# A change to a kernel

A Trainium2 kernel in raw Bass. Each change is traced through the code before it is run; then its result is given, and at the end why.

## The inputs

From the reference program:

~~~python
kernel_name = 'mk_conv_preact_d2_conv_nchw256_r2_909901'
_drawn_inputs = setup_inputs
def setup_inputs(seed: int=0):
    np.random.seed(seed)
    _w = jnp.asarray
    def _rec_inputs():
        import jax
        import jax.numpy as jnp
        _gk = jax.random.key(seed)
        x = -0.000125 + 0.9999 * jax.random.normal(jax.random.fold_in(_gk, 1), (2, 128, 128, 128), jnp.float32)
        return x
    x = _rec_inputs()
    def _L0_conv_setup():
        import jax, jax.numpy as jnp
        import numpy as np
        DIM = 128
        NUM_HEADS = 16
        WS = 8
        key = jax.random.key(seed)
        ks = jax.random.split(key, 6)
        B, C, H, W = (2, DIM, 128, 128)
        std = 1.0 / np.sqrt(C)
        x = jax.random.normal(ks[0], (B, C, H, W), dtype=jnp.float32)
        ac_w = jax.random.normal(ks[1], (C,), dtype=jnp.float32) * std
        ac_b = jax.random.normal(ks[2], (C,), dtype=jnp.float32) * 0.01
        qkv_w = jax.random.normal(ks[3], (3 * C, C), dtype=jnp.float32) * std
        proj_w = jax.random.normal(ks[4], (C, C), dtype=jnp.float32) * std
        proj_b = jax.random.normal(ks[5], (C,), dtype=jnp.float32) * 0.01
        return {'x': x, 'ac_w': ac_w, 'ac_b': ac_b, 'qkv_w': qkv_w, 'proj_w': proj_w, 'proj_b': proj_b}
    _L0_conv_all = _L0_conv_setup()
    _L0_conv_in = {k: v for k, v in _L0_conv_all.items() if k in ('ac_w', 'ac_b', 'qkv_w', 'proj_w', 'proj_b')}
    del _L0_conv_all
    def _L1_conv_setup():
        import jax, jax.numpy as jnp
        import numpy as np
        key = jax.random.key(seed)
        k1, k2, k3 = jax.random.split(key, 3)
        B, C, H, Wd = (16, 128, 56, 56)
        inp = jax.random.normal(k1, (B, C, H, Wd), dtype=jnp.float32)
        W = jax.random.normal(k2, (C, C, 3, 3), dtype=jnp.float32) / np.sqrt(C * 9)
        bias = jax.random.uniform(k3, (C, 1, 1), dtype=jnp.float32)
        return {'inp': inp, 'W': W, 'bias': bias}
    _L1_conv_all = _L1_conv_setup()
    _L1_conv_in = {k: v for k, v in _L1_conv_all.items() if k in ('W', 'bias')}
    del _L1_conv_all
    return {'x': x, 'L0_conv_ac_w': _L0_conv_in['ac_w'], 'L0_conv_ac_b': _L0_conv_in['ac_b'], 'L0_conv_qkv_w': _L0_conv_in['qkv_w'], 'L0_conv_proj_w': _L0_conv_in['proj_w'], 'L0_conv_proj_b': _L0_conv_in['proj_b'], 'L1_conv_W': _L1_conv_in['W'], 'L1_conv_bias': _L1_conv_in['bias']}
def setup_inputs(seed=0):
    import zlib
    import numpy as np
    out = dict(_drawn_inputs(seed))
    spreads = {}
    factors = {'L0_conv_ac_b': 40.345, 'L0_conv_proj_b': 5.661}
    for name, (base, spread) in spreads.items():
        noise = np.random.default_rng([zlib.crc32(name.encode()), seed]).standard_normal(out[name].shape)
        drawn = base * np.exp(spread * noise) if base else spread * noise
        out[name] = jnp.asarray(drawn.astype(out[name].dtype))
    for name, factor in factors.items():
        out[name] = (out[name] * factor).astype(out[name].dtype)
    return out
~~~

## The kernel

This version passes the check below. Parts that the changes do not touch are left out, as marked.

~~~python
from contextlib import ExitStack
import concourse.bass as bass
from concourse import mybir
F32 = mybir.dt.float32
F16 = mybir.dt.float16
ALU = mybir.AluOpType
ACT = mybir.ActivationFunctionType
AX = mybir.AxisListType
P = 128
BATCH = 2
C = 128
SIDE = 128
PIX = SIDE * SIDE
HEADS, HD, WS = 16, 8, 8
WIN = WS * WS
GROUPS, GC = 32, 4
EPS = 1e-5
UW = 8
UT = UW * WIN
UCOL = UW * WS
ACROSS = SIDE // UCOL
UNITS = PIX // UT
HR, HG, HJ = 2, 4, 2
PAIRS = UW // 2
PARTS = 3
ROWS = HJ * HD * PARTS
HROWS = HD * PARTS
HP = HEADS // 2
# ... lines 29 to 36 stand in the diff
CONV_SCALE = 256.0
TINY = 1e-12
CROWS = 8
CUNITS = SIDE // CROWS
HALO = CROWS + 2
# ... lines 42 to 44 left out
ROW_TAPS = 3
MATS = PLANES * ROW_TAPS
LOADS = 8
AHEAD = 4
def build(nc, x, ac_w, ac_b, qkv_w, proj_w, proj_b, conv_w, conv_b, out):
    stackd = nc.dram_tensor("stack_scratch", [BUFS, 2, P, PARTS, UT], F16, kind="Internal").ap()
    ctx = ExitStack()
    with ctx:
# ... lines 53 to 62 stand in the diff
        w_hi = sb("w_hi", [P, 3, P], F16)
        w_lo = sb("w_lo", [P, 3, P], F16)
        pw = sb("pw", [P, P])
        c_hi = sb("c_hi", [P, MATS, P], F16)
        c_lo = sb("c_lo", [P, MATS, P], F16)
        adds = sb("adds", [P, HJ, VC])
# ... lines 69 to 71 left out
        st = sb("st", [P, UNITS, 6])
        sc = sb("sc", [P, 24])
        cf = sb("cf", [P, 12])
# ... lines 75 to 77 left out
        m_pair = sb("m_pair", [PAIRS * HEADS, 2, P], F16)
# ... lines 79 to 81 left out
        aff = part(0, 512)
        gpre = part(512, 512)
        g32 = part(1024, 512)
        qk = part(1536, 1024).bitcast(F16).rearrange("p (s t) -> p s t", s=4)
        probs = part(2560, 2 * 1024).rearrange("p (s t) -> p s t", s=2)
        guess = [part(4608 + HALF * h, HALF) for h in range(2)]
        o_n = part(5120, 512)
# ... lines 89 to 104 left out
        ps = ctx.enter_context(nc.psum_tensor("ps", [P, 8, 512], F32))
        S_B, ST_B, PV_B, GA, GB = 0, 2, 4, 6, 7
        M_B = PV_B + 1
        NORM = 0
        names = {}
        def sem(name, per=1):
            s = ctx.enter_context(nc.semaphore(name))
            names[name] = (s, per)
            return s
        aff_done = sem("aff_done"); gpre_done = sem("gpre_done"); g32_done = sem("g32_done")
        g_hi_done = sem("g_hi_done"); g_lo_done = sem("g_lo_done")
        q_done = sem("q_done"); k_done = sem("k_done"); v_done = sem("v_done")
        q_hi_done = sem("q_hi_done"); q_lo_done = sem("q_lo_done")
# ... lines 118 to 125 stand in the diff
        st_done = sem("st_done", 4); exp_done = sem("exp_done", 4); pv_done = sem("pv_done", 4)
        ln_done = sem("ln_done", 2); guess_done = sem("guess_done", 2)
        scaled_out = sem("scaled_out", 2); near_out = sem("near_out", 2); less_done = sem("less_done", 2); o_done = sem("o_done", 2)
        proj_done = sem("proj_done"); res_done = sem("res_done"); x1_done = sem("x1_done")
        bn_done = sem("bn_done")
        cx_done = sem("cx_done"); even_planes = sem("even_planes", 2); odd_planes = sem("odd_planes", 2)
        x_hi_done = sem("x_hi_done", PLANES); x_lo_done = sem("x_lo_done", PLANES)
        conv_done = sem("conv_done", PLANES); m0_out = sem("m0_out"); m1_out = sem("m1_out"); m2_out = sem("m2_out", 2)
# ... lines 134 to 137 left out
        pool_set = sem("pool_set"); pe_step = sem("pe_step"); act_step = sem("act_step")
# ... lines 139 to 145 left out
        def after(eng, s, unit, k=None):
            name = next(n for n, (h, _) in names.items() if h is s)
            per = names[name][1]
            eng.wait_ge(s, unit * per + (AHEAD * per + (per if k is None else k)))
            if eng is nc.sync:
                settle(eng)
        def settle(eng):
            eng.sem_inc(settled, 1)
# ... lines 154 to 173 stand in the diff
            with eng.Fori(0, (CUNITS - 4) // 2) as t:
                one(t * 2 + 2, 0, False, False)
                one(t * 2 + 3, 1, False, False)
            for t in range(CUNITS - 2, CUNITS):
                one(t, t % 2, False, t == CUNITS - 1)
        def peeled(i, k):
            return isinstance(i, int) and i == k
# ... lines 181 to 186 left out
        def v_heads(e):
            rows = slice(64 * e, 64 * e + 64)
            return ps[rows, GA, :].rearrange("p (a j d) -> p a j d", j=HJ, d=HD)
        def v_columns(e, buf):
            return v_ext[64 * e:64 * e + 64, buf, :, :, :, HD * e:HD * e + HD].rearrange("p w a j d -> p (w a) j d")
        A_SLOPE, A_OFF, A_MEAN, C_SLOPE, C_OFF = 0, 1, 2, 3, 4
        S_QKV, S_CONV, R_QKV, R_CONV, R_EXP, R_RES, R_MINUS = 0, 1, 2, 3, 4, 5, 6
        @block.sync
        def _(sp):
            sp.dma_start(raw_qkv, qkv_w.rearrange("(t d) c -> d t c", t=3)).then_inc(w_in, 16)
            for c in range(2):
                sp.dma_start(raw_proj.rearrange("o (a j c d) -> o a j c d", j=HJ, c=2, d=HD)[:, :, :, c, :],
                             proj_w.rearrange("o (a c j d) -> o a c j d", c=2, j=HJ, d=HD)[:, :, c, :, :]).then_inc(w_in, 16)
            sp.dma_start(raw_conv, conv_w.rearrange("o i h w -> o i (h w)")).then_inc(w_in, 16)
            for i, v in enumerate((ac_w, ac_b, proj_b)):
                sp.dma_start(vecs[:, i:i + 1], v.rearrange("(c a) -> c a", a=1)).then_inc(w_in, 16)
            sp.dma_start(vecs[:, 3:4], conv_b.rearrange("c a b -> c (a b)")).then_inc(w_in, 16)
# ... lines 204 to 258 stand in the diff
                    after(sp, cadd_done, n)
                    after(sp, out_done, n - 1)
                    sp.dma_start(out[b, :, bass.ds(t * CROWS, CROWS), :], c_out[par][:, :, :]).then_inc(out_done, 16)
                def conv_one(t, par, top, bottom):
                    n = t + b * CUNITS
                    def refill(s, event):
                        sp.dma_start(img[:, bass.ds(s * CROWS, CROWS), :],
                                     x[b + 1, :, bass.ds(s * CROWS, CROWS), :]).then_inc(event, 16)
# ... lines 267 to 282 left out
        def _(pool):
# ... lines 284 to 291 left out
            pool.wait_ge(pool_set, 4)
            g.affine_select(out=ident[:, :], in_=ident[:, :], compare_op=ALU.not_equal, fill=1.0,
                            base=0, pattern=[[-1, P]], channel_multiplier=1).then_inc(pool_set, 1)
            pool.wait_ge(pool_set, 5)
            sv = share[:, :].rearrange("p (a c) -> p a c", c=GC)
            g.affine_select(out=sv, in_=sv, compare_op=ALU.is_ge, fill=0.0,
                            base=0, pattern=[[-GC, GROUPS], [0, GC]], channel_multiplier=1).then_inc(pool_set, 1)
            pool.wait_ge(pool_set, 6)
# ... lines 300 to 322 stand in the diff
                        after(pool, near_out, d, h + 1)
                        after(pool, proj_done, d - 1)
                        settle(pool)
                        g.tensor_scalar(near[h], near[h], -2.0, None, ALU.add).then_inc(less_done, 1)
# ... lines 327 to 343 stand in the diff
                iterations(pool, b, one, late=last_unit if b else None)
                def residual(t, n, par, strip=None):
                    after(pool, m3_out, n)
                    after(pool, m2_out, n)
                    x1 = img[:, bass.ds(t * CROWS, CROWS), :] if strip is None else strip[:, :, :]
                    g.tensor_tensor(c_out[par][:, :, :], c_out[par][:, :, :], x1, ALU.add).then_inc(cadd_done, 1)
# ... lines 350 to 379 left out
        def _(act):
# ... lines 381 to 388 left out
            a.copy(w_hi[:, :, :], ps[:, 0, 0:3 * P].rearrange("p (t d) -> p t d", t=3)).then_inc(act_step, 1)
            act.wait_ge(pe_step, 4)
            a.copy(pw[:, :], ps[:, 1, 0:P]).then_inc(act_step, 1)
            for j in range(MATS // 4):
                act.wait_ge(pe_step, 5 + j)
                a.copy(c_hi[:, 4 * j:4 * j + 4, :], ps[:, 2 + j, :].rearrange("p (t d) -> p t d", d=P)).then_inc(act_step, 1)
# ... lines 395 to 401 stand in the diff
                        after(act, pv_done, d, p - 1)
                        a.activation(probs[:, p % 2, :], ps[:, ST_B:ST_B + 2, :].rearrange("p w t -> p (w t)"), ACT.Exp,
                                     scale=ws[:, R_EXP:R_EXP + 1]).then_inc(exp_done, 1)
                    def guesses(d, h):
                        after(act, pv_done, d, 2 * h + 2)
                        after(act, scaled_out, d - 1, h + 1)
                        after(act, near_out, d - 1, h + 1)
# ... lines 409 to 466 stand in the diff
                    after(act, out_done, n - 2)
                    a.activation(outputs(c_out[par], 1), ps[:, PLANES * par + 1, :], ACT.Identity,
                                 scale=ws[:, R_CONV:R_CONV + 1], bias=vecs[:, 3:4]).then_inc(m1_out, 1)
                def conv_one(t, par, top, bottom):
# ... lines 471 to 497 left out
        def _(dve):
# ... lines 499 to 563 left out
            for b in range(BATCH):
                gm, r, t0, t1 = norm(2 * b)
                link(v.tensor_tensor(t0, r, vecs[:, 0:1], ALU.mult))
                link(v.tensor_tensor(t1, t0, gm, ALU.mult))
                link(v.tensor_tensor(sc[:, 9:10], vecs[:, 1:2], t1, ALU.subtract))
                link(v.tensor_tensor(cf[:, A_SLOPE:A_SLOPE + 1], t0, r, ALU.mult))
# ... lines 570 to 617 stand in the diff
                        v.scalar_tensor_tensor(out=gpre.rearrange("p (r c) -> p r c", r=WS),
                                               in0=img[:, bass.ds(row, WS), bass.ds(col, UCOL)],
# ... lines 620 to 632 stand in the diff
                link(v.tensor_copy(cf[:, C_SLOPE:C_SLOPE + 1], r))
                link(v.tensor_tensor(t0, gm, r, ALU.mult))
                v.tensor_scalar(cf[:, C_OFF:C_OFF + 1], t0, -1.0, None, ALU.mult).then_inc(coef_ready, 1)
                dve.wait_ge(coef_ready, 2 * b + 2)
# ... lines 637 to 642 left out
                def outputs_of(n, par, steps=(0, 1, 2, 3)):
                    for step in steps:
                        m, to, old, col, event = sums_of[step]
# ... lines 646 to 708 left out
        def _(pe):
# ... lines 710 to 722 left out
            for q in range(MATS):
                i, k = divmod(q, ROW_TAPS)
                src = mixed[:, i - 1, k, :] if i in (1, 2) else raw_conv[:, :, 3 * k + (0 if i == 0 else 2)]
                mm = t_.transpose(ps[:, 2 + q // 4, (q % 4) * P:(q % 4 + 1) * P], src, ident[:, :])
                if q % 4 == 3:
                    mm.then_inc(pe_step, 1)
            def norm_mean(k):
                pe.wait_ge(aggr_done, k + 1)
                t_.matmul(ps[:, NORM, 0:1], share[:, :], sc[:, 0:1], start=True, stop=True).then_inc(gmean_done, 1)
            def norm_variance(k):
                pe.wait_ge(dev_done, k + 1)
                t_.matmul(ps[:, NORM, 1:2], share[:, :], sc[:, 3:4], start=True, stop=True).then_inc(gvar_done, 1)
            def three(o, lhs_hi, lhs_lo, rhs_hi, rhs_lo, first=True, last=True):
                t_.matmul(o, lhs_hi, rhs_hi, start=first, stop=False)
                t_.matmul(o, lhs_lo, rhs_hi, start=False, stop=False)
                return t_.matmul(o, lhs_hi, rhs_lo, start=False, stop=last)
# ... lines 739 to 752 stand in the diff
                            l_hi, l_lo = g_hi[:, mb, tok], g_lo[:, mb, tok]
                            for k, (lhs, rhs) in enumerate(((l_hi, r_hi), (l_lo, r_hi), (l_hi, r_lo))):
                                for e in range(2):
# ... lines 756 to 772 stand in the diff
                        settle(pe)
                        for w in range(2):
                            tok = slice((2 * p + w) * WIN, (2 * p + w + 1) * WIN)
                            for g in range(HG):
                                h, c = g // 2, g % 2
                                for r in range(HR):
# ... lines 779 to 789 stand in the diff
                            after(pe, v_out, d)
# ... lines 791 to 797 stand in the diff
                            at = (p % 2) * P + w * WIN
                            for j in range(HJ):
                                for k, col in strips:
                                    col += 256 * w + WIN * j
                                    t_.matmul(ps[32 * k:32 * k + 32, PV_B + p // 2, at:at + WIN],
                                              v_pair(md, 2 * p + w, k)[:, 2 * HD * j:2 * HD * j + VC], probs[:, p % 2, col:col + WIN],
                                              start=(j == 0), stop=(j == HJ - 1))
                        at = HALF + (p % 2) * P
                        for j in range(HJ):
                            for k, col in strips:
                                both = probs[:, p % 2, :].rearrange("p (x q) -> p x q", q=256)
                                col = col % 256 + WIN * j
                                mm = t_.matmul(ps[32 * k:32 * k + 32, PV_B + p // 2, at:at + P],
# ... lines 811 to 872 stand in the diff
                def conv_one(t, par, top, bottom):
                    n = t + b * CUNITS
                    for i in range(PLANES):
                        bank = PLANES * par + i
                        after(pe, x_lo_done, n, i + 1)
                        after(pe, (m0_out, m1_out, m2_out, m3_out)[i], n - 2)
                        for k in range(ROW_TAPS):
                            q = i * ROW_TAPS + k
                            mm = three(ps[:, bank, :], c_hi[:, q, :], c_lo[:, q, :],
                                       x_hi[:, i, k:k + CROWS, :], x_lo[:, i, k:k + CROWS, :],
                                       first=(k == 0), last=(k == ROW_TAPS - 1))
# ... lines 884 to 908 left out
~~~

## The check

Each version is built for the chip and then run in the instruction-level simulator with its race detector on. The run must end, and the outputs must be finite and agree with the reference within bounds. A version can fail by a data race, a semaphore race, a deadlock, NaN or inf, wrong values, a read of memory that it has not written, or a refusal by the build. The simulator fills memory that was never written with NaN and refuses most reads of bytes that still belong to an earlier tile.

## Change 1, to the kernel above

~~~diff
--- before.py
+++ after.py
@@ -29,8 +29,7 @@
 VC = 4 * HD
 HALF = 256
 BUFS = 3
-TWO = 2
-TURN = 6
+FIRST = 4
 G_MAX = 6.0
 PAIR_MAX = 4096.0
 QKV_SCALE = PAIR_MAX / (G_MAX * C)
@@ -53,10 +52,8 @@
         def sb(name, shape, dt=F32):
             return ctx.enter_context(nc.sbuf_tensor(name, shape, dt))
         img = sb("img", [P, SIDE, SIDE])
-        q_pl = sb("q_pl", [P, TWO, HG, UT], F16)
-        k_bd = sb("k_bd", [P, TWO, HG, HJ, UT], F16)
-        k_pl = sb("k_pl", [P, TWO, HG, UT], F16)
-        q_bd = sb("q_bd", [P, TWO, HG, HJ, UT], F16)
+        k_pl = sb("k_pl", [P, BUFS, HG, UT], F16)
+        q_bd = sb("q_bd", [P, BUFS, HG, HJ, UT], F16)
         v_ext = sb("v_ext", [P, BUFS, UW, HP // HJ, HJ, VC])
         g_hi = sb("g_hi", [P, BUFS, UT], F16)
         g_lo = sb("g_lo", [P, BUFS, UT], F16)
@@ -118,8 +115,7 @@
         k_hi_done = sem("k_hi_done"); k_lo_done = sem("k_lo_done")
         v_out = sem("v_out", 2)
         q_sent = sem("q_sent", 32); k_sent = sem("k_sent", 32)
-        qc_in = sem("qc_in", 32); kc_in = sem("kc_in", 64)
-        qd_in = sem("qd_in", 64); kd_in = sem("kd_in", 32)
+        q_in = sem("q_in", 64); k_in = sem("k_in", 32)
         s_done = sem("s_done", 4); max_done = sem("max_done", 4)
         mt_done = sem("mt_done"); m_hi_done = sem("m_hi_done"); m_lo_done = sem("m_lo_done")
         m_in = sem("m_in", 64)
@@ -154,20 +150,18 @@
         def pixels(u):
             return (u // ACROSS) * WS, (u % ACROSS) * UCOL
         block = ctx.enter_context(nc.Block())
-        def iterations(eng, b, one, late=None):
-            def active(i):
-                return {s for s, lead in (("G", 4), ("H", 3), ("B", 2), ("C", 1), ("D", 0), ("E", -1), ("R", -2))
-                        if 0 <= i + lead < UNITS}
-            first, turns = 2, (UNITS - 6) // TURN
-            for i in range(-4, first):
-                if i == -2 and late:
+        def iterations(eng, b, one, late=None, at=1 - FIRST):
+            def live_at(i):
+                return lambda lead: 0 <= i + lead < UNITS
+            for i in range(-FIRST, FIRST):
+                if i == at and late:
                     late()
-                one(i, i % TURN, active(i))
-            with eng.Fori(0, turns) as t:
-                for k in range(TURN):
-                    one(t * TURN + (first + k), (first + k) % TURN, active(first))
-            for i in range(first + turns * TURN, UNITS + 2):
-                one(i, i % TURN, active(i))
+                one(i, i % BUFS, live_at(i))
+            with eng.Fori(0, (UNITS - 2 * FIRST) // BUFS) as t:
+                for k in range(BUFS):
+                    one(t * BUFS + (FIRST + k), (FIRST + k) % BUFS, live_at(FIRST))
+            for i in range(UNITS - FIRST, UNITS + FIRST):
+                one(i, i % BUFS, live_at(i))
         def conv_units(eng, b, one):
             one(0, 0, True, False)
             one(1, 1, False, False)
@@ -204,55 +198,42 @@
             rows = SIDE // LOADS
             for i in range(LOADS):
                 sp.dma_start(img[:, rows * i:rows * i + rows, :], x[0, :, rows * i:rows * i + rows, :]).then_inc(x_in[i], 16)
-            sp.wait_ge(pool_set, 10)
+            sp.wait_ge(pool_set, 9)
             for b in range(BATCH):
-                def one(i, m, on):
+                def one(i, m, live):
                     n = i + b * UNITS
-                    def write(d, which):
-                        lo, hi, sent = ((q_lo_done, q_hi_done, q_sent), (k_lo_done, k_hi_done, k_sent))[which]
-                        after(sp, lo, d)
-                        after(sp, hi, d)
-                        to = stackd[(m + 2) % BUFS, which]
+                    def write(which, lo, hi, sent):
+                        after(sp, lo, n + 3)
+                        after(sp, hi, n + 3)
+                        to = stackd[m, which]
                         sp.dma_start(to[:, 0:2, :], qk[:, 2 * which:2 * which + 2, :]).then_inc(sent, 16)
                         sp.dma_start(to[:, 2, :], qk[:, 1 + which, :]).then_inc(sent, 16)
-                    def plain(to, src, event):
-                        rows = src.rearrange("(r g a) s t -> r (a s) g t", r=HR, g=HG)
+                    if live(1):
+                        mb = (m + 1) % BUFS
+                        after(sp, m_hi_done, n + 1)
+                        after(sp, m_lo_done, n + 1)
+                        after(sp, st_done, n + 1 - BUFS)
                         for r in range(HR):
-                            sp.dma_start(to[64 * r:64 * r + ROWS, :, :], rows[r]).then_inc(event, 16)
-                    def spread(to, src, event):
-                        rows = src.rearrange("(r g j d) s t -> r j (d s) g t", r=HR, g=HG, j=HJ)
+                            for k in range(2):
+                                at = 64 * r + ROWS + k
+                                sp.dma_start(q_bd[at:at + 1, mb, :, :, :].rearrange("o g j (p t) -> o (g j p) t", p=PAIRS),
+                                             m_pair[32 * r:32 * r + 32, k, :]).then_inc(m_in, 16)
+                    if live(3):
+                        after(sp, q_in, n + 2)
+                        after(sp, k_in, n + 2)
+                        write(0, q_lo_done, q_hi_done, q_sent)
+                        write(1, k_lo_done, k_hi_done, k_sent)
+                        after(sp, st_done, n + 3 - BUFS)
+                        after(sp, q_sent, n + 3)
+                        q_rows = stackd[m, 0].rearrange("(r g j d) s t -> r j (d s) g t", r=HR, g=HG, j=HJ)
                         for r in range(HR):
                             for j in range(HJ):
                                 at = 64 * r + HROWS * j
-                                sp.dma_start(to[at:at + HROWS, :, j, :], rows[r, j]).then_inc(event, 16)
-                    if "D" in on:
-                        after(sp, m_hi_done, n)
-                        after(sp, m_lo_done, n)
-                        after(sp, st_done, n - TWO)
+                                sp.dma_start(q_bd[at:at + HROWS, m, :, j, :], q_rows[r, j]).then_inc(q_in, 16)
+                        after(sp, k_sent, n + 3)
+                        k_rows = stackd[m, 1].rearrange("(r g a) s t -> r (a s) g t", r=HR, g=HG)
                         for r in range(HR):
-                            for k in range(2):
-                                at = 64 * r + ROWS + k
-                                sp.dma_start(q_bd[at:at + 1, m % TWO, :, :, :].rearrange("o g j (p t) -> o (g j p) t", p=PAIRS),
-                                             m_pair[32 * r:32 * r + 32, k, :]).then_inc(m_in, 16)
-                    if "B" in on:
-                        after(sp, qd_in, n)
-                        after(sp, kd_in, n)
-                        write(n + 2, 1)
-                        write(n + 2, 0)
-                        after(sp, kc_in, n + 1)
-                        after(sp, qc_in, n + 1)
-                        after(sp, k_sent, n + 2)
-                        after(sp, s_done, n)
-                        spread(k_bd[:, m % TWO, :, :, :], stackd[(m + 2) % BUFS, 1], kc_in)
-                        after(sp, q_sent, n + 2)
-                        plain(q_pl[:, m % TWO, :, :], stackd[(m + 2) % BUFS, 0], qc_in)
-                    if "C" in on:
-                        if "B" not in on:
-                            after(sp, qd_in, n)
-                            after(sp, kd_in, n)
-                        after(sp, st_done, n + 1 - TWO)
-                        spread(q_bd[:, (m + 1) % TWO, :, :, :], stackd[(m + 1) % BUFS, 0], qd_in)
-                        plain(k_pl[:, (m + 1) % TWO, :, :], stackd[(m + 1) % BUFS, 1], kd_in)
+                            sp.dma_start(k_pl[64 * r:64 * r + ROWS, m, :, :], k_rows[r]).then_inc(k_in, 16)
                 iterations(sp, b, one)
                 def store(t, par):
                     n = t + b * CUNITS
@@ -300,23 +281,21 @@
             g.affine_select(out=sv, in_=sv, compare_op=ALU.is_ge, fill=0.0,
                             base=GC - 1, pattern=[[GC, GROUPS], [0, GC]], channel_multiplier=-1).then_inc(pool_set, 1)
             pool.wait_ge(pool_set, 7)
-            g.memset(k_bd[:, :, :, :, :].bitcast(F32), 0.0).then_inc(pool_set, 1)
+            g.memset(q_bd[:, :, :, :, :].bitcast(F32), 0.0).then_inc(pool_set, 1)
             pool.wait_ge(pool_set, 8)
-            g.memset(q_bd[:, :, :, :, :].bitcast(F32), 0.0).then_inc(pool_set, 1)
+            g.memset(k_pl[:, :, :, :], -PAIR_MAX).then_inc(pool_set, 1)
             pool.wait_ge(pool_set, 9)
-            g.memset(k_pl[:, :, :, :], -PAIR_MAX).then_inc(pool_set, 1)
+            g.memset(v_ext[:, :, :, :, :, :], 0.0).then_inc(pool_set, 1)
             pool.wait_ge(pool_set, 10)
-            g.memset(v_ext[:, :, :, :, :, :], 0.0).then_inc(pool_set, 1)
+            g.memset(adds[:, :, :], 0.0).then_inc(pool_set, 1)
             pool.wait_ge(pool_set, 11)
-            g.memset(adds[:, :, :], 0.0).then_inc(pool_set, 1)
-            pool.wait_ge(pool_set, 12)
             for j in range(HJ):
                 for c in range(2):
                     at = 2 * HD * j + HD * c
                     g.memset(adds[64 * c:64 * c + 64, j, at:at + HD], 1.0).then_inc(pool_set, 1)
-                    pool.wait_ge(pool_set, 13 + 2 * j + c)
+                    pool.wait_ge(pool_set, 12 + 2 * j + c)
             for b in range(BATCH):
-                def one(i, m, on):
+                def one(i, m, live):
                     n = i + b * UNITS
                     def quotient(d, h):
                         after(pool, scaled_out, d, h + 1)
@@ -327,17 +306,17 @@
                         after(pool, less_done, d, h + 1)
                         settle(pool)
                         g.tensor_tensor(o_n[:, HALF * h:HALF * h + HALF], near[h], scaled[h], ALU.mult).then_inc(o_done, 1)
-                    if "H" in on:
+                    if live(3):
                         after(pool, g_hi_done, n + 3)
-                        g.tensor_tensor(g_lo[:, m % BUFS, :], g32, g_hi[:, m % BUFS, :], ALU.subtract).then_inc(g_lo_done, 1)
-                    if "E" in on:
+                        g.tensor_tensor(g_lo[:, m, :], g32, g_hi[:, m, :], ALU.subtract).then_inc(g_lo_done, 1)
+                    if live(-1):
                         quotient(n - 1, 0)
-                    if "R" in on:
+                    if live(-2):
                         row, col = pixels(i - 2)
                         here = img[:, bass.ds(row, WS), bass.ds(col, UCOL)]
                         after(pool, res_done, n - 2)
                         g.tensor_tensor(here, here, res.rearrange("p (r c) -> p r c", r=WS), ALU.add).then_inc(x1_done, 1)
-                    if "E" in on:
+                    if live(-1):
                         quotient(n - 1, 1)
                 def last_unit():
                     residual(CUNITS - 1, b * CUNITS - 1, 1, kept[1])
@@ -395,7 +374,7 @@
             for b in range(BATCH):
                 root(2 * b)
                 act.preload_act_table_set("natural_log_exp_and_others")
-                def one(i, m, on):
+                def one(i, m, live):
                     n = i + b * UNITS
                     def exps(d, p):
                         after(act, st_done, d, p + 1)
@@ -409,58 +388,46 @@
                         a.activation(guess[h], ps[:, PV_B + h, HALF:2 * HALF], ACT.Ln).then_inc(ln_done, 1)
                         after(act, ln_done, d, h + 1)
                         a.activation(guess[h], guess[h], ACT.Exp, scale=-1.0).then_inc(guess_done, 1)
-                    if "D" in on:
-                        after(act, mt_done, n)
-                        after(act, m_in, n - 1)
+                    if live(2):
+                        if peeled(i, -2) and b == 0:
+                            act.wait_ge(pool_set, 10)
+                        after(act, v_done, n + 2)
+                        after(act, pv_done, n + 2 - BUFS)
+                        for e in range(2):
+                            a.copy(v_columns(e, (m + 2) % BUFS), v_heads(e)).then_inc(v_out, 1)
+                    if live(3):
+                        after(act, k_done, n + 3)
+                        after(act, k_sent, n + 2)
+                        a.copy(qk[:, 2, :], ps[:, GB, :]).then_inc(k_hi_done, 1)
+                    if live(0):
+                        exps(n, 1)
+                    if live(1):
+                        after(act, mt_done, n + 1)
+                        after(act, m_in, n)
                         a.mul(m_pair[:, 0, :], ps[0:PAIRS * HEADS, M_B, 0:P], 1.0 / PAIR_MAX).then_inc(m_hi_done, 1)
-                    if "B" in on:
-                        after(act, k_done, n + 2)
-                        after(act, k_sent, n + 1)
-                        a.copy(qk[:, 2, :], ps[:, GB, :]).then_inc(k_hi_done, 1)
-                    if "E" in on:
-                        exps(n - 1, 2)
-                    if "B" in on:
-                        after(act, q_done, n + 2)
-                        after(act, q_sent, n + 1)
+                    if live(3):
+                        after(act, q_done, n + 3)
+                        after(act, q_sent, n + 2)
                         a.copy(qk[:, 1, :], ps[:, GA, :]).then_inc(q_hi_done, 1)
-                    if "R" in on:
-                        after(act, proj_done, n - 2)
-                        after(act, x1_done, n - 3)
+                    if live(0):
+                        exps(n, 2)
+                        guesses(n, 0)
+                        exps(n, 3)
+                    if live(4):
+                        after(act, g32_done, n + 4)
+                        after(act, v_done, n + 4 - BUFS)
+                        a.copy(g_hi[:, (m + 4) % BUFS, :], g32).then_inc(g_hi_done, 1)
+                    if live(-1):
+                        after(act, proj_done, n - 1)
+                        after(act, x1_done, n - 2)
                         a.activation(res.rearrange("p (y n x) -> p n y x", y=WS, n=UW),
                                      ps[:, GB, :].rearrange("p (n y x) -> p n y x", y=WS, n=UW), ACT.Identity,
                                      scale=ws[:, R_RES:R_RES + 1], bias=vecs[:, 2:3]).then_inc(res_done, 1)
-                    if "E" in on:
-                        guesses(n - 1, 0)
-                        exps(n - 1, 3)
-                    if "B" in on:
-                        mb = (m + 2) % BUFS
-                        if peeled(i, -2) and b == 0:
-                            act.wait_ge(pool_set, 11)
-                        after(act, v_done, n + 2)
-                        after(act, pv_done, n + 2 - BUFS)
-                        for e in range(2):
-                            a.copy(v_columns(e, mb), v_heads(e)).then_inc(v_out, 1)
-                    if "H" in on:
-                        after(act, g32_done, n + 3)
-                        after(act, v_done, n)
-                        if peeled(i, -2) and b:
-                            after(act, cadd_done, b * CUNITS - 1)
-                        a.copy(g_hi[:, m % BUFS, :], g32).then_inc(g_hi_done, 1)
-                    if "D" in on:
-                        exps(n, 0)
-                    if "G" in on:
-                        row, col = pixels(i + 4)
-                        if peeled(i, -4):
-                            act.wait_ge(coef_ready, 2 * b + 1)
-                            after(act, x_lo_done, b * CUNITS - 1)
-                        after(act, gpre_done, n + 3)
-                        a.activation(aff.rearrange("p (r c) -> p r c", r=WS), img[:, bass.ds(row, WS), bass.ds(col, UCOL)],
-                                     ACT.Identity, scale=cf[:, A_SLOPE:A_SLOPE + 1], bias=cf[:, A_OFF:A_OFF + 1]).then_inc(aff_done, 1)
-                    if "D" in on:
-                        exps(n, 1)
-                    if "E" in on:
-                        guesses(n - 1, 1)
-                iterations(act, b, one, late=(lambda: first_out(b * CUNITS - 1, 1)) if b else None)
+                    if live(0):
+                        guesses(n, 1)
+                    if live(1):
+                        exps(n + 1, 0)
+                iterations(act, b, one, late=(lambda: first_out(b * CUNITS - 1, 1)) if b else None, at=-FIRST)
                 root(2 * b + 1)
                 def first_out(n, par):
                     after(act, conv_done, n, 2)
@@ -570,48 +537,51 @@
                 link(v.tensor_tensor(cf[:, A_OFF:A_OFF + 1], sc[:, 9:10], r, ALU.mult))
                 v.tensor_copy(cf[:, A_MEAN:A_MEAN + 1], gm).then_inc(coef_ready, 1)
                 dve.wait_ge(coef_ready, 2 * b + 1)
-                def one(i, m, on):
+                def one(i, m, live):
                     n = i + b * UNITS
                     def scale(d, h):
                         after(dve, guess_done, d, h + 1)
                         after(dve, o_done, d - 1, h + 1)
                         v.tensor_tensor(scaled[h], ps[:, PV_B + h, 0:HALF], guess[h], ALU.mult).then_inc(scaled_out, 1)
                         v.tensor_tensor(near[h], ps[:, PV_B + h, HALF:2 * HALF], guess[h], ALU.mult).then_inc(near_out, 1)
-                    def row_max(p):
-                        after(dve, s_done, n + 1, p + 1)
+                    def row_max(d, p):
+                        after(dve, s_done, d, p + 1)
                         if p == 0:
-                            after(dve, mt_done, n)
+                            after(dve, mt_done, d - 1)
                         v.tensor_reduce(m_all[:, 0, :, p],
                                         ps[:, S_B:S_B + 2, :].rearrange("p r (a k) -> p (r a) k", k=WIN), AX.X,
                                         ALU.max).then_inc(max_done, 1)
                     if peeled(i, 0) and b:
                         after(dve, out_done, b * CUNITS - 1)
-                    if "D" in on:
-                        after(dve, m_hi_done, n)
-                        v.scalar_tensor_tensor(out=m_pair[:, 1, :], in0=ps[0:PAIRS * HEADS, M_B, 0:P], scalar=1.0 / PAIR_MAX,
-                                               in1=m_pair[:, 0, :], op0=ALU.mult, op1=ALU.subtract).then_inc(m_lo_done, 1)
-                    if "C" in on:
-                        row_max(0)
-                    if "B" in on:
-                        after(dve, k_hi_done, n + 2)
-                        v.tensor_tensor(qk[:, 3, :], ps[:, GB, :], qk[:, 2, :], ALU.subtract).then_inc(k_lo_done, 1)
-                    if "B" in on:
-                        after(dve, q_hi_done, n + 2)
-                        v.tensor_tensor(qk[:, 0, :], ps[:, GA, :], qk[:, 1, :], ALU.subtract).then_inc(q_lo_done, 1)
-                    if "C" in on:
-                        row_max(1)
-                    if "E" in on:
+                    if live(3):
+                        after(dve, gpre_done, n + 3)
+                        after(dve, g_lo_done, n + 2)
+                        v.tensor_scalar(g32.rearrange("p (n y x) -> p y n x", n=UW, y=WS),
+                                        gpre.rearrange("p (y n x) -> p y n x", y=WS, n=UW),
+                                        0.0, G_MAX, ALU.max, ALU.min).then_inc(g32_done, 1)
+                    if live(-1):
                         scale(n - 1, 0)
-                    if "C" in on:
-                        row_max(2)
-                    if "R" in on:
-                        row, col = pixels(i - 2)
-                        after(dve, x1_done, n - 2)
-                        v.bn_stats(st[:, bass.ds(i - 2, 1), :].rearrange("p a s -> p (a s)"),
+                    if live(1):
+                        row_max(n + 1, 1)
+                    if live(4):
+                        row, col = pixels(i + 4)
+                        if peeled(i, -4):
+                            after(dve, x_lo_done, b * CUNITS - 1)
+                        after(dve, gpre_done, n + 3)
+                        v.tensor_scalar(aff.rearrange("p (r c) -> p r c", r=WS), img[:, bass.ds(row, WS), bass.ds(col, UCOL)],
+                                        cf[:, A_SLOPE:A_SLOPE + 1], cf[:, A_OFF:A_OFF + 1], ALU.mult, ALU.add).then_inc(aff_done, 1)
+                    if live(-4):
+                        row, col = pixels(i - 4)
+                        after(dve, x1_done, n - 4)
+                        v.bn_stats(st[:, bass.ds(i - 4, 1), :].rearrange("p a s -> p (a s)"),
                                    img[:, bass.ds(row, WS), bass.ds(col, UCOL)]).then_inc(bn_done, 1)
-                    if "C" in on:
-                        row_max(3)
-                    if "G" in on:
+                    if live(1):
+                        row_max(n + 1, 2)
+                    if live(-1):
+                        scale(n - 1, 1)
+                    if live(1):
+                        row_max(n + 1, 3)
+                    if live(4):
                         row, col = pixels(i + 4)
                         after(dve, aff_done, n + 4)
                         after(dve, g32_done, n + 3)
@@ -620,13 +590,17 @@
                                                scalar=cf[:, A_MEAN:A_MEAN + 1],
                                                in1=aff.rearrange("p (r c) -> p r c", r=WS),
                                                op0=ALU.subtract, op1=ALU.mult).then_inc(gpre_done, 1)
-                        after(dve, gpre_done, n + 4)
-                        after(dve, g_lo_done, n + 3)
-                        v.tensor_scalar(g32.rearrange("p (n y x) -> p y n x", n=UW, y=WS),
-                                        gpre.rearrange("p (y n x) -> p y n x", y=WS, n=UW),
-                                        0.0, G_MAX, ALU.max, ALU.min).then_inc(g32_done, 1)
-                    if "E" in on:
-                        scale(n - 1, 1)
+                    if live(1):
+                        after(dve, m_hi_done, n + 1)
+                        v.scalar_tensor_tensor(out=m_pair[:, 1, :], in0=ps[0:PAIRS * HEADS, M_B, 0:P], scalar=1.0 / PAIR_MAX,
+                                               in1=m_pair[:, 0, :], op0=ALU.mult, op1=ALU.subtract).then_inc(m_lo_done, 1)
+                    if live(3):
+                        after(dve, k_hi_done, n + 3)
+                        v.tensor_tensor(qk[:, 3, :], ps[:, GB, :], qk[:, 2, :], ALU.subtract).then_inc(k_lo_done, 1)
+                        after(dve, q_hi_done, n + 3)
+                        v.tensor_tensor(qk[:, 0, :], ps[:, GA, :], qk[:, 1, :], ALU.subtract).then_inc(q_lo_done, 1)
+                    if live(2):
+                        row_max(n + 2, 0)
                 iterations(dve, b, one, late=(lambda: outputs_of(b * CUNITS - 1, 1)) if b else None)
                 after(dve, bn_done, (b + 1) * UNITS - 1)
                 gm, r, t0, t1 = norm(2 * b + 1)
@@ -739,14 +713,13 @@
             norm_mean(0)
             norm_variance(0)
             for b in range(BATCH):
-                def one(i, m, on):
+                def one(i, m, live):
                     n = i + b * UNITS
-                    mb = (m + 2) % BUFS
-                    me = (m - 1) % BUFS
                     def project(which, bank, event):
                         three(ps[:, bank, :], w_hi[:, which, :], w_lo[:, which, :],
-                              g_hi[:, mb, :], g_lo[:, mb, :]).then_inc(event, 1)
+                              g_hi[:, m, :], g_lo[:, m, :]).then_inc(event, 1)
                     def v_rows():
+                        mb = (m + 2) % BUFS
                         r_hi, r_lo = (r[:, 2, :].rearrange("p (a c x) -> p a c x", c=2, x=HJ * HD) for r in (w_hi, w_lo))
                         for w in range(UW):
                             tok = slice(w * WIN, (w + 1) * WIN)
@@ -756,17 +729,19 @@
                                     mm = t_.matmul(ps[64 * e:64 * e + 64, GA, tok], lhs, rhs[:, :, e, :],
                                                    start=(k == 0), stop=(k == 2))
                         mm.then_inc(v_done, 1)
-                    def scores(p):
-                        after(pe, max_done, n + 1, p)
+                    def scores(d, md, p):
+                        after(pe, max_done, d, p)
                         settle(pe)
                         for g in range(HG):
-                            for w in range(2):
-                                tok = slice((2 * p + w) * WIN, (2 * p + w + 1) * WIN)
-                                for r in range(HR):
-                                    rows = slice(64 * r, 64 * r + ROWS)
-                                    mm = t_.matmul(ps[64 * w:64 * w + 64, S_B + r, g * P:g * P + P],
-                                                   q_pl[rows, (m + 1) % TWO, g, tok], k_bd[rows, (m + 1) % TWO, g, :, tok],
-                                                   start=True, stop=True)
+                            for j in range(HJ):
+                                for w in range(2):
+                                    tok = slice((2 * p + w) * WIN, (2 * p + w + 1) * WIN)
+                                    at = g * P + j * WIN
+                                    for r in range(HR):
+                                        rows = slice(64 * r, 64 * r + ROWS)
+                                        mm = t_.matmul(ps[64 * w:64 * w + 64, S_B + r, at:at + WIN],
+                                                       q_bd[rows, md, g, j, tok], k_pl[rows, md, g, tok],
+                                                       start=True, stop=True)
                         mm.then_inc(s_done, 1)
                     def scores_t(d, md, p):
                         after(pe, exp_done, d, p)
@@ -779,11 +754,11 @@
                                     rows = slice(64 * r, 64 * r + ROWS + 2)
                                     at = w * 256 + h * P
                                     mm = t_.matmul(ps[64 * c:64 * c + 64, ST_B + r, at:at + P],
-                                                   k_pl[rows, md % TWO, g, tok], q_bd[rows, md % TWO, g, :, tok],
+                                                   k_pl[rows, md, g, tok], q_bd[rows, md, g, :, tok],
                                                    start=True, stop=True)
                         mm.then_inc(st_done, 1)
                     def v_pair(md, w, k):
-                        return v_ext[:, md % BUFS, w, k, :, :].rearrange("p j y -> p (j y)")
+                        return v_ext[:, md, w, k, :, :].rearrange("p j y -> p (j y)")
                     def weigh(d, md, p):
                         after(pe, exp_done, d, p + 1)
                         if p == 0:
@@ -791,7 +766,7 @@
                         if p % 2 == 0:
                             after(pe, scaled_out, d - 1, p // 2 + 1)
                             after(pe, near_out, d - 1, p // 2 + 1)
-                        if p == 2 and "D" in on:
+                        if p == 2 and live(1):
                             after(pe, m_lo_done, d + 1)
                         strips = [(2 * r + a, 512 * r + P * a) for r in range(HR) for a in range(2)]
                         for w in range(2):
@@ -811,62 +786,62 @@
                                                adds[:, j, :], both[:, 2 * (k // 2):2 * (k // 2) + 2, col:col + WIN],
                                                start=(j == 0), stop=(j == HJ - 1))
                         mm.then_inc(pv_done, 1)
-                    def output(d):
-                        after(pe, o_done, d)
-                        t_.matmul(ps[:, GB, :], pw[:, :], o_n, start=True, stop=True).then_inc(proj_done, 1)
-                    me = (m - 1) % TURN
-                    if "B" in on:
-                        after(pe, g_lo_done, n + 2)
-                        after(pe, res_done, n - 3)
-                        if "R" not in on:
-                            after(pe, k_lo_done, n + 1)
-                        if peeled(i, -2) and b:
+                    if live(-1):
+                        weigh(n - 1, (m - 1) % BUFS, 3)
+                    if live(0):
+                        after(pe, m_in, n)
+                        scores_t(n, m, 0)
+                    if live(1):
+                        scores(n + 1, (m + 1) % BUFS, 2)
+                    if live(2):
+                        after(pe, q_lo_done, n + 2)
+                        v_rows()
+                    if live(3):
+                        after(pe, g_lo_done, n + 3)
+                        if live(-2):
+                            after(pe, res_done, n - 2)
+                        else:
+                            after(pe, k_lo_done, n + 2)
+                        if peeled(i, -3) and b:
                             after(pe, m3_out, b * CUNITS - 1)
                         project(1, GB, k_done)
-                    if "C" in on:
-                        after(pe, qc_in, n + 1)
-                        after(pe, kc_in, n + 1)
-                        scores(0)
-                    if "E" in on:
-                        weigh(n - 1, me, 1)
-                        scores_t(n - 1, me, 2)
-                    if "B" in on:
-                        after(pe, v_out, n + 1)
+                    if live(0):
+                        scores_t(n, m, 1)
+                    if live(1):
+                        scores(n + 1, (m + 1) % BUFS, 3)
+                    if live(0):
+                        weigh(n, m, 0)
+                    if live(3):
+                        after(pe, v_out, n + 2)
                         project(0, GA, q_done)
-                    if "C" in on:
-                        scores(1)
-                    if "E" in on:
-                        weigh(n - 1, me, 2)
-                    if "R" in on:
-                        if "B" in on:
-                            after(pe, k_lo_done, n + 2)
-                        after(pe, res_done, n - 3)
-                        output(n - 2)
-                    if "E" in on:
-                        scores_t(n - 1, me, 3)
-                    if "B" in on:
-                        after(pe, q_lo_done, n + 2)
-                        v_rows()
-                    if "C" in on:
-                        scores(2)
-                    if "E" in on:
-                        weigh(n - 1, me, 3)
-                    if "D" in on:
-                        after(pe, m_in, n)
-                        after(pe, qd_in, n)
-                        after(pe, kd_in, n)
-                        scores_t(n, m, 0)
-                    if "C" in on:
-                        scores(3)
-                    if "D" in on:
-                        weigh(n, m, 0)
-                        scores_t(n, m, 1)
-                    if "C" in on:
-                        after(pe, scaled_out, n - 1)
-                        after(pe, near_out, n - 1)
+                    if live(1):
+                        if live(-1):
+                            after(pe, scaled_out, n - 1)
+                            after(pe, near_out, n - 1)
+                        else:
+                            after(pe, m_lo_done, n)
                         after(pe, max_done, n + 1)
                         t_.transpose(ps[:, M_B, 0:P], m_all[:, :, :, :].rearrange("p e h a -> p (e h a)"),
                                      ident[:, :]).then_inc(mt_done, 1)
+                    if live(0):
+                        scores_t(n, m, 2)
+                        weigh(n, m, 1)
+                    if live(2):
+                        after(pe, q_in, n + 2)
+                        after(pe, k_in, n + 2)
+                        scores(n + 2, (m + 2) % BUFS, 0)
+                    if live(-1):
+                        if live(3):
+                            after(pe, k_lo_done, n + 3)
+                        else:
+                            after(pe, res_done, n - 2)
+                        after(pe, o_done, n - 1)
+                        t_.matmul(ps[:, GB, :], pw[:, :], o_n, start=True, stop=True).then_inc(proj_done, 1)
+                    if live(0):
+                        scores_t(n, m, 3)
+                        weigh(n, m, 2)
+                    if live(2):
+                        scores(n + 2, (m + 2) % BUFS, 1)
                 iterations(pe, b, one)
                 norm_mean(2 * b + 1)
                 norm_variance(2 * b + 1)
~~~

### Trace

1. The diff, in order:
 - Constants: `TWO`, `TURN` go; `FIRST = 4` comes.
 - Buffers: `q_pl`, `k_bd` go; `k_pl`, `q_bd` get three slots.
 - Semaphores: `q_in` (64) and `k_in` (32) replace four.
 - `iterations`: i from -4 to 35, modulus 3, `live(lead)`; `late` at -3 (ACT at -4).
 - SP: DMA order and slots.
 - Pool: `pool_set` one lower from 8 on.
 - ACT: new order; the `aff` activation and the `cadd_done` wait go.
 - DVE: takes `aff`; new order; `bn_stats` at lead -4.
 - PE: scores from `q_bd` and `k_pl`; new order on banks 0-7.

2. Loop arithmetic. UNITS = 16384/512 = 32. Peeled: -4..3. Fori: 24/3 = 8 trips, i = 4..27. Tail: 28..35. The first Fori m is 4 % 3 = 1, and unit i always sits in slot i % 3. Inside the Fori, i+4 is at most 31 and i-4 at least 0, so `live_at(FIRST)` is true for every lead used. The last `live(-4)` is i = 35, unit 31, as the later `bn_done` wait needs.

3. Space and counts. Per partition the removed pair held 8 + 16 KiB and the kept pair grows from 24 to 36 KiB, so the total shrinks. `q_in` gets 4 DMAs of 16 = 64, `k_in` 2 = 32, `m_in` 4 = 64: all agree with the declarations. Pool: q_bd makes 8, k_pl 9, v_ext 10, adds 11, strips 12..15. SP waits 9, ACT waits 10 before `v_ext`, Pool waits up to 12+2+1 = 15. `adds` reaches PE through `g_lo_done`, which Pool issues only after that wait. The PE prologue's waits are not printed.

4. Do the new scores compute the same numbers? Stationary is `q_bd[rows, md, g, j, tok]`, moving is `k_pl[rows, md, g, tok]`, 48 rows. In q_bd only rows 24j..24j+23 are non-zero for that j, from the memset and the DMA `(d s)`; k_pl rows `(a s)` have the same order j, d, s. Planes are lo,hi,hi against hi,lo,hi. The output column `g*P + j*WIN` matches the row-max view. Rows 48 and 49 are outside the 48.

5. Slot reuse of q_bd and k_pl: SP writes unit n+3 after `st_done, n + 3 - BUFS`, that is all four `scores_t(n)`. Plain scores of n preceded them on PE, whose matmuls complete in program order per the Trainium skill's TensorE page. Scratch slot m: `q_in` and `k_in` of n+2 are awaited before rewriting, so unit n's reads have landed. In batch 1, unit 32 takes slot 0, last used by unit 30, while the wait names 29; the conv phase and the norm matmuls lie between on PE and SP, so this closes.

6. Does PE at iteration i wait on something later than itself?
 - `scores(n+1,2)` needs row_max(n+1,1), whose scores came at the end of PE i-1.
 - The k projection needs `g_lo_done` n+3: Pool i after g_hi (ACT i-1), after g32 (first in DVE i). DVE i-1 ends on row_max(n+1,0), fed by PE i-1.
 - `scores_t(n,1)` needs exps(n,0), last in ACT i-1, whose `guesses(n-1,1)` needs weigh(n-1,3), first in PE i, and whose st_done comes from PE's second step.
 - The transpose needs `scaled_out` n-1 both halves: scale(n-1,1) follows guess_done from ACT i-1 and precedes row_max(n+1,3) in DVE.
 - The projection of n-1 needs `k_lo_done` n+3: DVE m_lo first, from this iteration's transpose.
 - `weigh(n,2)` needs m_lo n+1, likewise available.
 - q_in n+2 comes from SP i-1, which needs st_done n-1.
 No cycle appears.

7. PSUM banks. GB: k of n+3 waits `res_done` n-2, or `k_lo_done` n+2 while i < 2; the projection then waits k_lo n+3, or res n-2 in the tail. At i = 1 the first projection (unit 0) comes after the k step, so the else branch suffices. GA: v_rows after q_lo n+2, q after v_out n+2. Bank 5: the transpose waits both scale halves of n-1, or m_lo n when i is 0 or -1; weigh p = 2 waits m_lo n+1. Bank 4: weigh p = 0 waits scale half 0 of n-1. Banks 0-1 wait max_done, banks 2-3 exp_done. Every reader is finished before the next writer.

8. Shared SBUF. g_hi unit n+4 takes slot (m+1)%3, last unit n+1, and waits `v_done, n + 4 - BUFS` = n+1. g_lo follows through g_hi_done. g32 waits g_lo n+2, gpre waits g32 n+3, aff waits gpre n+3. Probs: exps(n+1,0) waits three pv counts of n. v_ext waits pv n-1. qk waits k_sent or q_sent n+2.

9. DVE's `aff`: two fp32 [P,1] scalars of one dtype, SBUF input, mult then add; legal. cf is written by DVE and awaited through `coef_ready`; aff to gpre is awaited through `aff_done`.

10. Batch boundary: is the dropped `cadd_done` wait covered? At b = 1, ACT's g_hi of unit 33 needs g32 33, which needs g_lo 32, which Pool issues after its late residual at i = -3. Before, that residual ran at -2, so only the explicit wait gave this order; now the chain holds. Late cycle: DVE's late outputs need ACT's late first_out, which precedes ACT's one(-4). ACT then waits g32 32, issued by DVE after its late call. No cycle.

11. Does the `out_done` wait at DVE i = 0 still cover early writes? exps(32,0) now depends only on m_lo 32, from DVE i = -1, so it can write `probs[:, 0]` before that wait. `probs[:, 1]` is ordered, since scores_t(32,1) follows scores(33,2), which needs a row_max after the wait. If `c_out[0]` lies on probs slot 0, SP's `after(sp, out_done, n - 1)` before the last store covers unit 14; only `c_out[1]` there would be exposed. The layout lines are left out, so no failure can be shown.

12. Forecast: the printed lines close every chain. The riskiest new access is the early `probs[:, 0]` write at the batch boundary, closed for `c_out[0]` by SP's `out_done` wait; a race there is the remaining risk. A pass is expected.

Verdict before the run: it passes the check (chance of passing: 80 in 100).

### Result

The version passed the check. It also gave the right result on a Trainium2 chip.

## Why change 1 passed

A near version deadlocked:

~~~text
DeadlockException: Deadlock detected!
simulate(): machine quiescent with 5 timeline(s) still parked — deadlock:
  Core 0: DVE waits for ACT, ACT waits for DVE.
  The program has branches, so an instruction said to be still to come may never run.
  Core 0: DVE is stuck at I-4950 (EventSemaphore, just before kernel.py:622): m1_out (Sem143) is 19 and must be >= 20. ACT I-3033 (Activation, kernel.py:435) would add 1, but comes 3 instructions after I-3029, where ACT is stuck; 6 more instructions would add to it.
[cut]
~~~

From that version to this one:

~~~diff
--- before.py
+++ after.py
@@ -151,9 +151,9 @@
             return (u // ACROSS) * WS, (u % ACROSS) * UCOL
         block = ctx.enter_context(nc.Block())
-        def iterations(eng, b, one, late=None):
+        def iterations(eng, b, one, late=None, at=1 - FIRST):
             def live_at(i):
                 return lambda lead: 0 <= i + lead < UNITS
             for i in range(-FIRST, FIRST):
-                if i == 1 - FIRST and late:
+                if i == at and late:
                     late()
                 one(i, i % BUFS, live_at(i))
@@ -428,5 +428,5 @@
                     if live(1):
                         exps(n + 1, 0)
-                iterations(act, b, one, late=(lambda: first_out(b * CUNITS - 1, 1)) if b else None)
+                iterations(act, b, one, late=(lambda: first_out(b * CUNITS - 1, 1)) if b else None, at=-FIRST)
                 root(2 * b + 1)
                 def first_out(n, par):
~~~

It holds because, at the start of batch 1, ACT finishes its part of the old convolution unit before its first peeled trip of the new batch. The call `late=(lambda: first_out(b * CUNITS - 1, 1)) if b else None, at=-FIRST` runs `first_out(15, 1)` before `one(-4, ...)`. DVE and Pool keep `at=1 - FIRST`, that is -3.

In the near version ACT also used -3. ACT's `one(-4, ...)` has `live(4)` true and reaches `after(act, g32_done, n + 4)` with n = 28, so it waits for unit 32. DVE makes that value under `live(3)`, first true at i = -3, after its own late call `outputs_of(15, 1)`. That call needs `m1_out` of unit 15, which only ACT's late `first_out` gives.

The message fits: the wait value is 15 + 4 + 1 = 20, the count is 19 (offset 4 plus units 0 to 14), and ACT's Activation I-3033 comes after I-3029, where ACT is stuck. The part shown does not print what I-3029 waits for, but it says that ACT waits for DVE, and among the waits of `one(-4, ...)` and `first_out` only `g32_done` is raised by DVE. With `at=-FIRST` the increment precedes that wait and the cycle is gone.

The deciding rule, that an engine passes a wait before issuing what follows it, comes from the code and the message. The passing version ran to the end and was also right on the chip.

The trace in hindsight. Step 10 decided it: it orders ACT's late `first_out` before `one(-4)` and DVE's `g32` of unit 32 after DVE's late call, which rules out exactly the cycle of the near version. Step 6 covers the steady order.

Step 11 is false in "depends only on m_lo 32": `exps(32,0)` also waits for three `pv_done` counts of unit 31, and `m_in` needs `m_hi_done` 32 too. Its point, that the write can come before DVE's `out_done` wait at i = 0, does not stand: in the same trip ACT waits for `g32_done` of unit 35 before `exps(32,0)`, and DVE makes that unit's g32 after its `out_done` wait.

Step 11's overlap of `c_out[1]` with `probs` slot 0 rested on left-out layout lines; the run reported no race there. Step 3 left the PE prologue's waits open, and the run shows no failure there.

To carry over. When a software pipeline's leads change, run each engine's first peeled trip at the batch boundary by hand, and check that leftover work of the last phase stands before the first wait whose producer itself needs that work.
